# A change to a kernel

A Trainium2 kernel in raw Bass. Each change is traced through the code before it is run; then its result is given, and at the end why.

## The inputs

From the reference program:

~~~python
kernel_name = 'mk_decoder_preln_d2_seqx_r4_78df49'
~~~

The reference program's inputs, by name, type and shape:

~~~text
x: float32 [8, 256, 512]
ctx_2048: float32 [8, 256, 512]
mask_BxS2_ik0: int32 [8, 256]
L0_attn_w_qkv: float32 [1536, 512]
L0_attn_w_out: float32 [512, 512]
L0_attn_w_c1: float32 [128, 512]
L0_attn_w_c2: float32 [1, 128]
L0_xattn_Wq: float32 [512, 512]
L0_xattn_bq: float32 [512]
L0_xattn_Wk: float32 [512, 512]
L0_xattn_bk: float32 [512]
L0_xattn_Wv: float32 [512, 512]
L0_xattn_bv: float32 [512]
L0_xattn_Wo: float32 [512, 512]
L0_xattn_bo: float32 [512]
L0_xattn_ln_gamma: float32 [512]
L0_xattn_ln_beta: float32 [512]
L0_xattn_residual_scale: float32 []
L0_ffn_gate_weight: float32 [64, 512]
L0_ffn_Wg: float32 [64, 352, 512]
L0_ffn_Wu: float32 [64, 352, 512]
L0_ffn_Wd: float32 [64, 512, 352]
L0_ffn_Sg: float32 [704, 512]
L0_ffn_Su: float32 [704, 512]
L0_ffn_Sd: float32 [512, 704]
L1_attn_in_proj_w: float32 [1284, 512]
L1_attn_conv_w: float32 [768, 4]
L1_attn_conv_b: float32 [768]
L1_attn_dt_bias: float32 [4]
L1_attn_A_log: float32 [4]
L1_attn_D: float32 [4]
L1_attn_norm_w: float32 [512]
L1_attn_out_proj_w: float32 [512, 512]
L1_xattn_gamma: float32 []
L1_ffn_Wr: float32 [512, 8]
L1_ffn_br: float32 [8]
L1_ffn_W1: float32 [512, 2048]
L1_ffn_b1: float32 [2048]
L1_ffn_W2: float32 [2048, 512]
L1_ffn_b2: float32 [512]
L1_ffn_A1: float32 [8, 16, 512]
L1_ffn_B1: float32 [8, 2048, 16]
L1_ffn_A2: float32 [8, 16, 2048]
L1_ffn_B2: float32 [8, 512, 16]
~~~

## The kernel

This version passes the check below. Parts that the changes do not touch are left out, as marked.

~~~python
from contextlib import ExitStack
import numpy as np
import concourse.bass as bass
from concourse import mybir
ALU = mybir.AluOpType
ACT = mybir.ActivationFunctionType
AX = mybir.AxisListType
F32 = mybir.dt.float32
U32 = mybir.dt.uint32
I32 = mybir.dt.int32
F32R = mybir.dt.float32r
BF16 = mybir.dt.bfloat16
P = 128
NSEQ, S, D = 8, 256, 512
T = NSEQ * S
NT = S // P
KC = D // P
EPS = 1e-5
HEADS = 16
HD = D // HEADS
HPC = P // HD
WINDOW = 64
QK_SCALE = float(np.float32(HD ** -0.5))
SCORE_CLIP = 50.0
ROOT_HD = float(np.float32(HD ** 0.5))
NEG = -1e30
BAND = S - P + WINDOW
LPAIRS = HEADS // 2
SUM_ONE = float(np.float32(1.0) + np.float32(1e-8))
E, M, TOPK = 64, 352, 6
NG, TG = 8, 3
EPG = E // NG
CAP = 192
MS = 704
MS_CHUNKS = [(m, min(P, MS - m)) for m in range(0, MS, P)]
M_CHUNKS = [(m, min(P, M - m)) for m in range(0, M, P)]
C_TILES = [(0, P), (P, CAP - P)]
SMALL = CAP - P
PRODUCTS = ((0, 0), (0, 1), (1, 0))
DROPPED = 1 << 15
TURN_SEMS = """
stats_ready rstd_ready normed_ready rowsT_psum colsT_ready dve_link pool_link attn_ready out_psum
# ... lines 43 to 49 stand in the diff
wq_in w_hi w_lo slot_a slot_b colsT_lo
""".split()
TURN_SEMS_2 = """
hThi_ready hTlo_ready gu_hi gu_lo sd_hi sd_lo router_psum negmax_router exp_router gate_psum tanh_ready
act_sh_ready ahi_ready alo_ready down_psum shared_ready left_ready place_ready route_ready sel_ready pos_psum slot_ready route_init
hr_in0 hr_in1 xr_in0 xr_in1 so_out0 so_out1 rt_out0 rt_out1
""".split()
TURN_SEMS_3 = """
h_hi_ready h_lo_ready cx_hi_ready cx_lo_ready srec_ready recT_psum rec_ready
xbc_psum xbc_raw_ready conv_ready convtanh_ready xbc_ready z_psum ztanh_ready zs_ready dt_psum
dtabs_ready dtexp_ready dtone_ready dtln_ready dA_ready tri_ready bc_psum decay_psum decay_ready
w_ready xrows_psum xrows_ready xdt_ready y_psum gated_ready sumsq_ready gated_norm
s_psum smin_ready sexp_ready sT_psum sT_act sT_dve ret_psum x_out_ready yk_used
routes_in cx_in cxT_in
# ... lines 64 to 99 left out
def layernorm_stats(dve, sy, src, st, mv, before=None):
    for j in range(NT):
        if before is not None:
            before(j)
        sy.link(dve, "dve_link", dve.bn_stats(st[:, j, :], src[:, j, :]))
        dve.bn_aggr(mv[:, j, :], st[:, j, :]).then_inc(sy["stats_ready"], 1)
def layernorm_apply(dve, sy, k, src, dst, mv, rstd):
    for j in range(NT):
        dve.wait_ge(sy["rstd_ready"], NT * k + j + 1)
        dve.tensor_scalar(dst[:, j, :], src[:, j, :], mv[:, j, 0:1], rstd[:, j:j + 1],
                          ALU.subtract, ALU.mult).then_inc(sy["normed_ready"], 1)
def layernorm_rows(dve, sy, k, src, dst, st, mv, rstd, before=None):
    layernorm_stats(dve, sy, src, st, mv, before)
    layernorm_apply(dve, sy, k, src, dst, mv, rstd)
def rstd_pool(pool, sy, k, mv, ve, rstd, minus_half):
    for j in range(NT):
        pool.wait_ge(sy["stats_ready"], NT * k + j + 1)
        sy.link(pool, "pool_link", pool.tensor_scalar(ve[:, j:j + 1], mv[:, j, 1:2], EPS, None, ALU.add))
        pool.tensor_tensor(rstd[:, j:j + 1], ve[:, j:j + 1], minus_half[:, 0:1], ALU.pow
                           ).then_inc(sy["rstd_ready"], 1)
def transposes_pe(pe, ident, src, bank, j):
    for kc in range(KC):
        ins = pe.transpose(bank[:, kc * P:(kc + 1) * P], src[:, j, kc * P:(kc + 1) * P], ident)
    return ins
def project_pe(pe, out, lhs_of, rhs_of, chunks=KC):
# ... lines 125 to 132 stand in the diff
           "clipped_ready": 2 * LPAIRS, "xprobs_ready": LPAIRS, "xpv_psum": KC, "xrec_ready": 1, "xrecT_psum": 2,
           "xrec_copied": 2, "xattn_ready": 2, "delta_psum": NT, "delta_taken": NT, "clip_bounds": 1, "beta_added": 1}
def due(name, i, k):
    return i * PER_SEQ[name] + k
def shared_weights(nc, ctx):
    shapes = {"w_gate": [P, KC, E], "w_sg": [P, KC, MS], "w_su": [P, KC, MS], "w_sd": [P, len(MS_CHUNKS), D],
              "hr0": [P, NT, D]}
    return {n: ctx.enter_context(nc.sbuf_tensor(n, shape, F32)) for n, shape in shapes.items()}
def phase1(nc, sy, const, dr, held, nseq=NSEQ):
    with ExitStack() as ctx:
        def sb(name, shape, dt=F32):
            return ctx.enter_context(nc.sbuf_tensor(name, shape, dt))
        w_slot = [sb(f"w_slot{b}", [P, KC, 2, D], F32R) for b in range(2)]
# ... lines 146 to 152 stand in the diff
        rs, rs_bo = sb("rs", [P, 1]), sb("rs_bo", [P, D])
        mask_i = sb("mask_i", [P, NT], I32)
        hi = sb("hi", [P, NT])
        x = sb("x", [P, NT, D])
        xn = sb("xn", [P, NT, D])
        hn = sb("hn", [P, NT, D])
        h = sb("h", [P, NT, D])
        hT2 = [sb(f"hT_{part}", [P, KC, S], F32R) for part in ("hi", "lo")]
        oT = sb("oT", [P, KC, S])
        ctxT = sb("ctxT", [P, KC, S])
        arena = sb("arena", [P, 4096])
        qk_raw = arena[:, 0:2 * KC * S].rearrange("p (c s) -> p c s", c=2 * KC)
        wmask = arena[:, 2048:2048 + P + BAND]
# ... lines 166 to 171 stand in the diff
        smin, ssum = sb("lmin", [P, LPAIRS, 2, 2]), sb("lsums", [P, KC, NT, HPC])
# ... lines 173 to 178 stand in the diff
        ident, bank, bank_pair = const["ident"], const["bank"], const["bank_pair"]
        last = nseq - 1
        Q, K, V, XQ = range(4)
        flat = {n: held[n][:].rearrange("p a b -> p (a b)") for n in ("w_sg", "w_su", "w_sd")}
        NP = KC * D
        def raw_piece(u, n):
            if u < XQ:
                return flat[("w_sg", "w_su", "w_sd")[u]][:, n * D:(n + 1) * D]
            return (flat["w_sg"][:, NP:NP + D], flat["w_su"][:, NP:NP + D], flat["w_sd"][:, NP:NP + D],
                    flat["w_sd"][:, NP + D:NP + 2 * D])[n]
        def split_done(u, n):
            return KC * u + n + 1
        def stored(u):
            return 16 * (u // 2 + 1)
        def loaded(u, i):
            if u in (Q, V):
                return 32 + 80 * (i - 1) + (16 if u == Q else 80)
            return 32 + 32 * (i - 1) + (16 if u == K else 32)
# ... lines 197 to 201 left out
            return 4 * i + (3 if i < last else 2)
        def norm_out(i):
            return norm_delta(i) + 1
        def normed_in(i):
            return 0 if i == 0 else NT * (3 * i - 1)
        def normed_attn(i):
            return NT * (3 * i + 1)
        def normed_out(i):
            return NT * (3 * i + (3 if i < last else 2))
        def turned_in(i):
            return NT * 2 * i
        def turned_attn(i):
            return NT * (2 * i + 1)
        def key_bank(i, c):
# ... lines 216 to 222 stand in the diff
            def load_x(i):
                sp.dma_start(xn[:], dr["x"][i]).then_inc(sy["x_in"], 16)
            def load_ctx(i):
                sp.dma_start(ctxT[:], dr["ctxT"][i]).then_inc(sy["ctx_in"], 16)
                sp.dma_start(mask_i[:], dr["mask"][i]).then_inc(sy["mask_in"], 16)
            def store(i):
                sp.wait_ge(sy["normed_ready"], normed_out(i) + NT)
                sp.dma_start(dr["normed_rows"][i].rearrange("(t p) d -> p t d", p=P), h[:]).then_inc(sy["rows_out"], 16)
                sp.dma_start(dr["mid"][i], x[:]).then_inc(sy["rows_out"], 16)
            def load_raw(u, n, end, sem):
                first = raw_piece(u, n)
                sp.dma_start(first if end == n + 1 else flat[("w_sg", "w_su", "w_sd")[u]][:, n * D:end * D],
                             dr["w_units"][:, u, n * D:end * D]).then_inc(sy[sem], 16)
            def store_unit(u):
                sp.wait_ge(sy["w_lo"], split_done(u, KC - 1))
                sp.dma_start(dr["w_split"][u], w_slot[u % 2][:].bitcast(F32)).then_inc(sy[f"slot_{'ab'[u % 2]}"], 16)
            def load_unit(u, n=0, end=KC):
                sp.dma_start(w_slot[u % 2][:, n:end].bitcast(F32), dr["w_split"][u, :, n:end]
# ... lines 241 to 247 stand in the diff
            sp.dma_start(wmask, dr["wmask"]).then_inc(sy["w1_in"], 16)
            load_ctx(0)
            store_unit(Q)
            for n in range(KC):
                load_raw(XQ, n, n + 1, "w1b_in")
            for dst, src in ((rs, "rs"), (bk, "bk"), (bq, "bq"), (w_x["k"], "w_xk"), (w_x["v"], "w_xv"),
                             (w_out, "w_out"), (rows_bc, "rows_bc"), (w_x["o"], "w_xo")):
                sp.dma_start(dst[:], dr[src]).then_inc(sy["w1b_in"], 16)
            sp.dma_start(held["w_gate"][:], dr["w_gate"]).then_inc(sy["shared_in"], 16)
            for i in range(nseq):
                if i == 0:
                    for u in (K, V, XQ):
                        store_unit(u)
                else:
                    for n in range(KC):
                        sp.wait_ge(sy["qk_proj"], due("qk_proj", i, n + 1))
                        load_unit(V, n, n + 1)
                    store(i - 1)
                    sp.wait_ge(sy["qk_proj"], due("qk_proj", i, 2 * KC))
                    load_unit(XQ)
                if i < last:
                    sp.wait_ge(sy["v_psum"], due("v_psum", i, NT))
                    if i == 0:
                        sp.wait_ge(sy["slot_a"], stored(V))
                    load_unit(Q)
# ... lines 273 to 280 left out
                    load_unit(K)
# ... lines 282 to 298 left out
        def _(pool):
            rstd_pool(pool, sy, norm_in(0), mv, ve, rstd, const["minus_half"])
            pool.memset(probs[:, :, :, P:P + WINDOW], 0.0).then_inc(sy["init1"], 1)
            sy.link(pool, "init1_link", pool.memset(one_hot[:], 0.0))
            pool.memset(one_hot[:, 0, KC:HD], SUM_ONE)
            for c in range(KC):
                pool.memset(one_hot[:, c, c:c + 1], SUM_ONE)
            sy.link(pool, "init1_link", pool.memset(spread[:], 0.0))
            pool.affine_select(out=spread[:].rearrange("p c (r d) -> p c r d", r=HPC),
                               in_=spread[:].rearrange("p c (r d) -> p c r d", r=HPC),
                               compare_op=ALU.not_equal, fill=1.0, base=0,
                               pattern=[[-1, KC], [-HD, HPC], [0, HD]], channel_multiplier=1
                               ).then_inc(sy["init1"], 1)
            pool.wait_ge(sy["w1_in"], n_early * 16)
# ... lines 313 to 325 stand in the diff
                sy.link(pool, "pool_link", pool.tensor_scalar(hi[:], hi[:], 0.5, None, ALU.is_gt))
                pool.tensor_scalar(hi[:], hi[:], 2 * SCORE_CLIP * ROOT_HD, -SCORE_CLIP * ROOT_HD,
                                   ALU.mult, ALU.add).then_inc(sy["clip_bounds"], 1)
                rstd_pool(pool, sy, norm_attn(i), mv, ve, rstd, const["minus_half"])
                if i == 0:
                    pool.wait_ge(sy["w1b_in"], n_late * 16)
                    pool.wait_ge(sy["rs_ready"], 1)
                    pool.tensor_scalar(rs_bo[:], rows_bc[:, 1, :], rs[:, 0:1], None, ALU.mult)
                if i < last:
                    rstd_pool(pool, sy, norm_in(i + 1), mv, ve, rstd, const["minus_half"])
                pool.wait_ge(sy["normed_ready"], normed_attn(i) + NT)
                for j in range(NT):
                    ins = pool.tensor_tensor(x[:, j, :], x[:, j, :], rows_bc[:, 3, :], ALU.add)
                ins.then_inc(sy["beta_added"], 1)
            rstd_pool(pool, sy, norm_delta(last), mv, ve, rstd, const["minus_half"])
            rstd_pool(pool, sy, norm_out(last), mv, ve, rstd, const["minus_half"])
            sy.end_turn(pool, 0, 0, "pool_link")
        @block.scalar
        def _(act):
            def split_hi(u, n):
                if u >= V:
                    act.wait_ge(sy[f"slot_{'ab'[u % 2]}"], stored(u - 2))
                    act.wait_ge(sy["qk_proj"], due("qk_proj", 0, KC * (u - 1)))
                if u == XQ:
                    act.wait_ge(sy["w1b_in"], n_late * 16)
                else:
                    act.wait_ge(sy["wq_in" if u == Q else "w1_in"], 16 if u == Q else n_early * 16)
# ... lines 353 to 364 left out
            def values_copy(i, j):
                act.wait_ge(sy["v_psum"], due("v_psum", i, j + 1))
                act.activation(v[:, j, :], bank(6 + j)[:, :], ACT.Copy).then_inc(sy["v_ready"], 1)
            def copy_recips(i, c):
# ... lines 369 to 371 left out
                act.activation(rec[:, c % 2, :], bank(4 + c % 2)[:, S:2 * S], ACT.Copy
                               ).then_inc(sy["lrec_copied"], 1)
            for n in range(KC):
                split_hi(Q, n)
            cols_copy(turned_in(0))
            act.wait_ge(sy["init1"], 2)
            for i in range(nseq):
                for c in range(2 * KC):
                    act.wait_ge(sy["qk_proj"], due("qk_proj", i, c + 1))
                    act.activation(qk_raw[:, c, :], bank(2 + c % 2)[:, 0:S], ACT.Copy,
                                   scale=-QK_SCALE if c < KC else 1.0).then_inc(sy["qk_raw_ready"], 1)
                    if i == 0:
                        split_hi(K if c < KC else V, c % KC)
                values_copy(i, 0)
                for n in range(LPAIRS):
                    c, r = n // 2, 2 * (n % 2)
                    act.wait_ge(sy["lmin_ready"], due("lmin_ready", i, n + 1))
# ... lines 389 to 405 left out
                if i == 0:
                    act.wait_ge(sy["w1b_in"], n_late * 16)
                    keys_copy(0, 0, KC)
                cols_copy(turned_attn(i))
                for c in range(KC):
                    act.wait_ge(sy["xq_psum"], due("xq_psum", i, c + 1))
                    act.activation(qk[:, c, :], bank(6 + c % 2)[:, 0:S], ACT.Identity, bias=bq[:, c:c + 1]
                                   ).then_inc(sy["xq_ready"], 1)
                for n in range(LPAIRS):
# ... lines 415 to 417 left out
                    if i < last and n in (0, LPAIRS - 1):
                        keys_copy(i + 1, n // (LPAIRS - 1), n // (LPAIRS - 1) + 1)
                if i < last:
                    cols_copy(turned_in(i + 1))
                for half in range(2):
                    act.wait_ge(sy["xrecT_psum"], due("xrecT_psum", i, half + 1))
                    act.activation((cosq, sinq)[half][:].rearrange("p c s -> p (c s)"), bank(half)[:, :], ACT.Copy
# ... lines 425 to 429 left out
        def _(pe):
            def rows_to_cols(src, normed, at):
                for j in range(NT):
                    pe.wait_ge(sy["normed_ready"], normed + j + 1)
                    transposes_pe(pe, ident, src, turned_bank(at, j), j).then_inc(sy["rowsT_psum"], 1)
# ... lines 435 to 441 left out
            def from_columns(out, u, c, first=0, end=3):
                return products(out, lambda p, kc: w_slot[u % 2][:, c, p, kc * P:(kc + 1) * P],
                                lambda p, kc: hT2[p][:, kc, :], ((0, 0), (1, 0), (0, 1)), first, end)
            def weights_in(u, i, n):
                if i == 0:
                    pe.wait_ge(sy["w_lo"], split_done(u, n))
                elif n == KC - 1 or u != V:
                    pe.wait_ge(sy[f"slot_{'ab'[u % 2]}"], loaded(u, i))
            def keys(i, chunks):
                for c in chunks:
                    if i == 0 and c >= 2:
                        pe.wait_ge(sy["xk_ready"], due("xk_ready", i, c - 1))
                    if i >= 1 and c == 1:
                        pe.wait_ge(sy["xk_ready"], due("xk_ready", i, 1))
                    if i >= 1 and c >= 2:
                        pe.wait_ge(sy["colsT_lo"], turned_in(i) + NT)
# ... lines 458 to 482 stand in the diff
                weights_in(V, i, KC - 1)
# ... lines 484 to 490 stand in the diff
                    pe.matmul(bank_pair(2 * (n % 2))[:, k, 0:P + BAND], ident_b[:], wmask_b[:], start=True,
                              stop=True)
                c = n // 2
                for q0, k0, at, width in ((0, 0, 0, P), (P, WINDOW, P, BAND)):
                    for k in range(2):
                        rows = slice((2 * (n % 2) + k) * HD, (2 * (n % 2) + k + 1) * HD)
                        ins = pe.matmul(bank_pair(2 * (n % 2))[:, k, at:at + width], qk[rows, c, q0:q0 + P],
                                        qk[rows, KC + c, k0:k0 + width], start=False, stop=True,
                                        skip_group_check=True)
                ins.then_inc(sy["scores_psum"], 1)
            def turn_probs(i, n):
                pe.wait_ge(sy["probs_ready"], due("probs_ready", i, 2 * n + 2))
                if n >= 1:
                    pe.wait_ge(sy["probsT_ready"], due("probsT_ready", i, n))
                else:
                    pe.wait_ge(sy["v_ready"], due("v_ready", i, NT))
# ... lines 507 to 511 left out
            def local_values(i, c):
# ... lines 513 to 515 left out
                for kt, (at, q0) in enumerate(((0, 0), (S, P))):
                    for r in range(HPC):
                        hh = c * HPC + r
                        n = hh // 2
                        ins = pe.matmul(bank(4 + c % 2)[r * HD:(r + 1) * HD, q0:S], v[:, kt, hh * HD:(hh + 1) * HD],
                                        probsT[:, n % 3, hh % 2, at:at + S - q0], start=(kt == 0), stop=(kt == 1),
                                        tile_position=(0, r * HD), skip_group_check=True)
# ... lines 523 to 532 left out
            def cross_scores(i, n):
                if n >= 2:
                    pe.wait_ge(sy["clipped_ready"], due("clipped_ready", i, 2 * (n - 1)))
                for kt in range(NT):
                    for k in range(2):
                        rows = slice((2 * (n % 2) + k) * HD, (2 * (n % 2) + k + 1) * HD)
                        ins = pe.matmul(bank_pair(2 * (n % 2))[:, k, kt * S:(kt + 1) * S],
                                        xkT[rows, n // 2, kt * P:(kt + 1) * P], qk[rows, n // 2, :],
                                        start=True, stop=True)
                ins.then_inc(sy["xs_psum"], 1)
            def cross_heads(i, c):
                pe.wait_ge(sy["xprobs_ready"], due("xprobs_ready", i, 2 * c + 2))
                for kt in range(NT):
                    for r in range(HPC):
                        hh = c * HPC + r
                        pe.matmul(bank(4 + c // 2)[r * HD:(r + 1) * HD, (c % 2) * S:(c % 2 + 1) * S],
                                  xv[:, kt, hh * HD:(hh + 1) * HD], xprobs[:, (hh // 2) % 4, kt, hh % 2, :],
                                  start=(kt == 0), stop=(kt == NT - 1), tile_position=(0, r * HD),
                                  skip_group_check=True)
                for kt in range(NT):
                    for r in range(HPC):
                        hh = c * HPC + r
                        ins = pe.matmul(bank(6)[r * HD:(r + 1) * HD, 0:S], one_hot[:, c, :],
                                        xprobs[:, (hh // 2) % 4, kt, hh % 2, :], start=(c == 0 and kt == 0),
                                        stop=(c == KC - 1 and kt == NT - 1), tile_position=(0, r * HD),
# ... lines 558 to 560 left out
            for i in range(nseq):
# ... lines 562 to 565 left out
                if i == 0:
                    values(i, 0)
                for n in range(LPAIRS + 4):
                    if n < LPAIRS:
                        scores(i, n)
                    if n == 1:
                        values(i, 1)
                    if 2 <= n < LPAIRS + 2:
# ... lines 574 to 577 left out
                if i == 0:
                    pe.wait_ge(sy["w1b_in"], n_late * 16)
# ... lines 580 to 591 left out
                weights_in(XQ, i, KC - 1)
                for c in range(2):
                    from_columns(bank(6 + c)[:, 0:S], XQ, c, 0, 2)
                pe.wait_ge(sy["colsT_lo"], turned_attn(i) + NT)
                for c in range(2):
                    from_columns(bank(6 + c)[:, 0:S], XQ, c, 2, 3).then_inc(sy["xq_psum"], 1)
                for c in range(2, KC):
                    pe.wait_ge(sy["xq_ready"], due("xq_ready", i, c - 1))
                    from_columns(bank(6 + c % 2)[:, 0:S], XQ, c).then_inc(sy["xq_psum"], 1)
                pe.wait_ge(sy["xq_ready"], due("xq_ready", i, KC))
                pe.wait_ge(sy["xv_ready"], due("xv_ready", i, NT))
                for n in range(LPAIRS + 2):
                    if n < LPAIRS:
# ... lines 605 to 608 left out
                    if i < last and n == LPAIRS + 1:
# ... lines 610 to 612 left out
                pe.wait_ge(sy["clipped_ready"], due("clipped_ready", i, 2 * LPAIRS))
                if i < last:
                    rows_to_cols(hn, normed_in(i + 1), turned_in(i + 1))
                pe.wait_ge(sy["xrec_ready"], due("xrec_ready", i, 1))
                for c in range(KC):
                    ins = pe.matmul(bank(c // 2)[:, (c % 2) * S:(c % 2 + 1) * S], spread[:, c, :], xrec,
                                    start=True, stop=True)
                    if c % 2:
                        ins.then_inc(sy["xrecT_psum"], 1)
                if i < last:
                    keys(i + 1, range(2, KC))
                pe.wait_ge(sy["xattn_ready"], due("xattn_ready", i, 2))
                for j in range(NT):
                    project_pe(pe, bank(6 + j)[:, :], lambda kc: oT[:, kc, j * P:(j + 1) * P],
                               lambda kc: w_x["o"][:, kc, :]).then_inc(sy["delta_psum"], 1)
            sy.end_turn(pe, 0, 0)
        @block.vector
# ... lines 630 to 640 stand in the diff
                dve.bn_aggr(mv[:, j, :], st[:, j, :]).then_inc(sy["stats_ready"], 1)
            def delta(i, j):
                dve.wait_ge(sy["delta_psum"], due("delta_psum", i, j + 1))
                dve.scalar_tensor_tensor(out=h[:, j, :], in0=bank(6 + j)[:, :], scalar=rs[:, 0:1], in1=rs_bo[:],
                                         op0=ALU.mult, op1=ALU.add).then_inc(sy["delta_taken"], 1)
                dve.wait_ge(sy["delta_taken"], due("delta_taken", i, j + 1))
                stats(j, h)
            def centred(i, j):
                dve.wait_ge(sy["stats_ready"], NT * norm_delta(i) + j + 1)
                ln(dve.scalar_tensor_tensor(out=h[:, j, :], in0=h[:, j, :], scalar=mv[:, j, 0:1],
                                            in1=rows_bc[:, 2, :], op0=ALU.subtract, op1=ALU.mult))
            def add_delta(i, j):
                dve.wait_ge(sy["rstd_ready"], NT * norm_delta(i) + j + 1)
                dve.wait_ge(sy["beta_added"], due("beta_added", i, 1))
                ln(dve.scalar_tensor_tensor(out=x[:, j, :], in0=h[:, j, :], scalar=rstd[:, j:j + 1],
                                            in1=x[:, j, :], op0=ALU.mult, op1=ALU.add))
                stats(j, x)
            def recips(i, c):
                dve.wait_ge(sy["probs_ready"], due("probs_ready", i, HPC * (c + 1)))
# ... lines 660 to 662 left out
                dve.tensor_copy(recb[:, c % 2, :].rearrange("p (t r d) -> p t r d", t=NT, r=HPC),
                                ssum[:, c].unsqueeze(3).broadcast_to([P, NT, HPC, HD])
                                ).then_inc(sy["lrec_ready"], 1)
            def divide(i, c):
                dve.wait_ge(sy["lrec_copied"], due("lrec_copied", i, c + 1))
                dve.tensor_tensor(oT[:, c, :], bank(4 + c % 2)[:, 0:S], rec[:, c % 2, :], ALU.mult
# ... lines 669 to 674 left out
            def split_lo(u, n):
                dve.wait_ge(sy["w_hi"], split_done(u, n))
                dve.tensor_tensor(w_slot[u % 2][:, n, 1, :], raw_piece(u, n), w_slot[u % 2][:, n, 0, :].bitcast(F32),
                                  ALU.subtract).then_inc(sy["w_lo"], 1)
# ... lines 679 to 681 left out
                    dve.wait_ge(sy["colsT_ready"], at + j + 1)
                    dve.tensor_tensor(hT2[1][:, :, cols], turned_bank(at, j)[:, :].rearrange("p (c t) -> p c t", c=KC),
                                      hT2[0][:, :, cols].bitcast(F32), ALU.subtract).then_inc(sy["colsT_lo"], 1)
            dve.wait_ge(sy["x_in"], 16)
            layernorm_rows(dve, sy, norm_in(0), xn, hn, st, mv, rstd)
            for n in range(KC):
                split_lo(Q, n)
            cols_lo(turned_in(0))
            ln(dve.tensor_copy(ident_b[:], ident))
            dve.wait_ge(sy["w1_in"], n_early * 16)
            ln(dve.tensor_copy(wmask_b[:], wmask))
            for i in range(nseq):
                if i >= 1:
                    for j in range(NT):
# ... lines 696 to 711 stand in the diff
                        dve.tensor_reduce(smin[:, n, 0, :], pair[:, :, 0:P], AX.X, ALU.min)
                        dve.tensor_reduce(smin[:, n, 1, :], pair[:, :, P:P + BAND], AX.X, ALU.min
                                          ).then_inc(sy["lmin_ready"], 1)
                    if n >= 2:
                        m = n - 2
                        dve.wait_ge(sy["probsT_psum"], due("probsT_psum", i, m + 1))
                        if m >= 3:
                            dve.wait_ge(sy["pv_psum"], due("pv_psum", i, (m - 3) // 2 + 1))
                        dve.tensor_copy(probsT[:, m % 3], bank_pair(6)[:, :, 0:P + S]
                                        ).then_inc(sy["probsT_ready"], 1)
                    if n >= 3 and n % 2 == 1:
                        recips(i, (n - 3) // 2)
                    if i == 0 and 3 <= n < 3 + KC:
                        split_lo(XQ, n - 3)
# ... lines 726 to 729 left out
                if i == 0:
                    dve.wait_ge(sy["w1b_in"], n_late * 16)
# ... lines 732 to 737 left out
                layernorm_apply(dve, sy, norm_attn(i), x, h, mv, rstd)
# ... lines 739 to 743 left out
                if i < last:
                    dve.wait_ge(sy["x_in"], (i + 2) * 16)
                    layernorm_rows(dve, sy, norm_in(i + 1), xn, hn, st, mv, rstd)
                dve.wait_ge(sy["clip_bounds"], due("clip_bounds", i, 1))
                for n in range(LPAIRS):
# ... lines 749 to 759 left out
                for half in range(2):
                    dve.wait_ge(sy["xrec_copied"], due("xrec_copied", i, half + 1))
                    dve.tensor_tensor(oT[:, 2 * half:2 * half + 2, :].rearrange("p c s -> p (c s)"),
                                      bank(4 + half)[:, :], (cosq, sinq)[half][:].rearrange("p c s -> p (c s)"),
# ... lines 764 to 768 left out
            for j in range(NT):
                add_delta(last, j)
            layernorm_apply(dve, sy, norm_out(last), x, h, mv, rstd)
            sy.end_turn(dve, 0, 0, "dve_link")
def shared_expert(nc, sy, const, dr, held, nseq=NSEQ):
    with ExitStack() as ctx:
        def sb(name, shape, dt=F32):
            return ctx.enter_context(nc.sbuf_tensor(name, shape, dt))
# ... lines 777 to 810 left out
        zeros = sb("zeros", [P, E * CAP // P], I32)
        last_c, last_i = sb("last_c", [E, 1]), sb("last_i", [E, 1], I32)
        ident, bank = const["ident"], const["bank"]
# ... lines 814 to 869 left out
        def _(pool):
# ... lines 871 to 890 left out
            pool.memset(zeros[:], 0).then_inc(sy["zeros_set"], 1)
            pool.wait_ge(sy["zeros_set"], 1)
            pool.dma_start(dr["slot_token"].rearrange("(p c) o -> p (c o)", p=P), zeros[:]
# ... lines 894 to 1037 left out
        def _(dve):
            def ln(ins):
                sy.link(dve, "dve_link", ins)
# ... lines 1041 to 1074 left out
            def groups(s):
                dve.wait_ge(sy["exp_router"], NT * (s + 1))
                ln(dve.reciprocal(rrec[:], rsum[:]))
                ln(dve.tensor_tensor(sc[:], ex[:], rrec[:].unsqueeze(2).broadcast_to([P, NT, E]), ALU.mult))
# ... lines 1079 to 1087 left out
                ln(dve.tensor_tensor(geq[:].rearrange("p j g k -> p j k g"),
                                     iota8.unsqueeze(1).unsqueeze(1).broadcast_to([P, NT, TG, NG]),
                                     gidxf[:, :, 0:TG].unsqueeze(3).broadcast_to([P, NT, TG, NG]), ALU.is_equal))
                ln(dve.tensor_reduce(gmask[:], geq[:], AX.X, ALU.add))
                dve.tensor_tensor(tsc[:].rearrange("p j (g e) -> p (j g) e", g=NG),
                                  sc[:].rearrange("p j (g e) -> p (j g) e", g=NG),
                                  gmask[:].rearrange("p j g -> p (j g)").unsqueeze(2).broadcast_to([P, NT * NG, EPG]),
                                  ALU.mult).then_inc(sy["left_ready"], 1)
            def experts(s):
# ... lines 1097 to 1108 left out
                ln(dve.tensor_tensor(eeq[:].rearrange("p j e k -> p j k e"),
                                     iota64.unsqueeze(1).unsqueeze(1).broadcast_to([P, NT, TOPK, E]),
                                     eidxf[:, :, 0:TOPK].unsqueeze(3).broadcast_to([P, NT, TOPK, E]), ALU.is_equal))
                dve.tensor_reduce(sel[:], eeq[:], AX.X, ALU.add).then_inc(sy["sel_ready"], 1)
            def slots_of_experts(s):
# ... lines 1114 to 1117 left out
                ln(dve.tensor_tensor(pos[:], places, carry[:].unsqueeze(1).broadcast_to([P, NT, E]), ALU.add))
                ln(dve.tensor_tensor(carry[:], carry[:], counted, ALU.add))
                ln(dve.tensor_scalar(taken[:], pos[:], float(CAP - 1), float(DROPPED), ALU.is_ge, ALU.mult))
                ln(dve.scalar_tensor_tensor(out=pos[:], in0=pos[:], scalar=float(CAP - 1),
                                            in1=ebase[:].unsqueeze(1).broadcast_to([P, NT, E]),
                                            op0=ALU.min, op1=ALU.add))
                dve.tensor_tensor(pos[:], pos[:], taken[:], ALU.add).then_inc(sy["place_ready"], 1)
            def slots(s):
                dve.wait_ge(sy["place_ready"], s + 1)
                ln(dve.tensor_tensor(junk[:], eeq[:].rearrange("p j e k -> p j k e"),
                                     pos[:].unsqueeze(2).broadcast_to([P, NT, TOPK, E]), ALU.mult))
# ... lines 1129 to 1169 left out
def phase2(nc, sy, const, dr, next_weights):
    with ExitStack() as ctx:
        def sb(name, shape, dt=F32):
            return ctx.enter_context(nc.sbuf_tensor(name, shape, dt))
# ... lines 1174 to 1186 left out
        ident, bank = const["ident"], const["bank"]
# ... lines 1188 to 1202 left out
        def _(sp):
# ... lines 1204 to 1230 left out
            for dst, src in next_weights:
                sp.dma_start(dst, src).then_inc(sy["w3_in"], 16)
# ... lines 1233 to 1418 left out
LD_SCALE = float(np.float32(1.0) / np.sqrt(np.float32(LD)))
# ... lines 1420 to 1436 left out
def mixers(nc, sy, const, dr, tiles, nseq=NSEQ):
    with ExitStack() as ctx:
        def sb(name, shape, dt=F32):
            return ctx.enter_context(nc.sbuf_tensor(name, shape, dt))
# ... lines 1441 to 1460 left out
        st, mv = two("st3", [P, NT, 6]), two("mv3", [P, NT, 2])
        ve, rstd = two("ve3", [P, NT]), two("rstd3", [P, NT])
        def view(at, *shape):
            n = int(np.prod(shape))
# ... lines 1465 to 1477 left out
        ident, bank, bank_pair = const["ident"], const["bank"], const["bank_pair"]
# ... lines 1479 to 1545 left out
        def _(pool):
# ... lines 1547 to 1566 left out
            def norm(s, count):
                rstd_pool(pool, sy, count, mv[s % 2], ve[s % 2], rstd[s % 2], const["minus_half"])
            def triangles(k):
# ... lines 1570 to 1573 left out
                for m, (src, t) in enumerate(((tri_gt[:], 0), (tri_gt[:], 1), (tri_le[:, P:2 * P], 1))):
                    at = (b * NT + t) * MH + hd
                    ins = pool.tensor_scalar(trid[b][:, hd, m, :], src, dts[:, 9, at:at + 1], None, ALU.mult)
# ... lines 1577 to 1954 left out
        def _(dve):
            def ln(ins):
                sy.link(dve, "dve_link", ins)
# ... lines 1958 to 1970 left out
            def stats(s, j, src):
                ln(dve.bn_stats(st[s % 2][:, j, :], src[:, j, :]))
                dve.bn_aggr(mv[s % 2][:, j, :], st[s % 2][:, j, :]).then_inc(sy["stats_ready"], 1)
            def apply(s, j, src, count):
                b = s % 2
                dve.wait_ge(sy["rstd_ready"], NT * count + j + 1)
                dve.tensor_scalar(h[b][:, j, :], src[:, j, :], mv[b][:, j, 0:1], rstd[b][:, j:j + 1],
# ... lines 1978 to 1983 left out
            def time_steps(at, end, first, last):
# ... lines 1985 to 1990 left out
                ln(dve.tensor_tensor(grouped(v), grouped(DT[:, at:end]),
                                     dt_bias.unsqueeze(1).broadcast_to([P, groups, MH]), ALU.add))
# ... lines 1993 to 2005 left out
                dve.tensor_tensor(grouped(da), grouped(dt), neg_a[:].unsqueeze(1).broadcast_to([P, groups, MH]),
# ... lines 2007 to 2078 left out
            def recips(s, g):
# ... lines 2080 to 2082 left out
                dve.tensor_copy(y[b][:, g, :].rearrange("p (l r d) -> p l r d", l=4, r=HPT),
                                ssum[b][:, g].unsqueeze(3).broadcast_to([P, 4, HPT, LD])).then_inc(sy["srec_ready"], 1)
# ... lines 2085 to 2184 left out
def lora_ffn(nc, sy, const, dr, norms, nseq=NSEQ):
    with ExitStack() as ctx:
        def sb(name, shape, dt=F32):
            return ctx.enter_context(nc.sbuf_tensor(name, shape, dt))
# ... lines 2189 to 2204 left out
        st, mv = sb("st4", [P, NT, 6]), sb("mv4", [P, NT, 2])
        ve, rstd = sb("ve4", [P, NT]), sb("rstd4", [P, NT])
# ... lines 2207 to 2210 left out
        ident, bank = const["ident"], const["bank"]
# ... lines 2212 to 2230 left out
        def _(sp):
# ... lines 2232 to 2242 left out
            for dst, src in ((fixed_raw, "w_fixed"), (br[:], "br_bc"), (bias1[:], "bias1"),
                             (bias2_bc[:], "bias2_bc")):
                sp.dma_start(dst, dr[src]).then_inc(sy["f_fixed_in"], 16)
# ... lines 2246 to 2270 left out
        def _(pool):
            pool.iota(erow[:], pattern=[[1, LE], [0, LR]], base=0, channel_multiplier=0,
                      allow_small_or_imprecise_dtypes=True).then_inc(sy["f_init"], 1)
            rstd_pool(pool, sy, norms, mv, ve, rstd, const["minus_half"])
            for g in range(last):
                s, f = g // FC, g % FC
                if f == 4 and s + 1 < nseq:
                    rstd_pool(pool, sy, norms + s + 1, mv, ve, rstd, const["minus_half"])
# ... lines 2279 to 2466 left out
        def _(dve):
            def ln(ins):
                sy.link(dve, "dve_link", ins)
            def stats(s):
                dve.wait_ge(sy["f_x_in"], 16 * (s + 1))
                layernorm_stats(dve, sy, xin, st, mv)
# ... lines 2473 to 2546 left out
            layernorm_apply(dve, sy, norms, xin, xin, mv, rstd)
# ... lines 2548 to 2560 left out
            for g in range(last + LAG + 1):
# ... lines 2562 to 2576 left out
                if s + 1 < nseq:
                    if f == 3:
                        stats(s + 1)
                    if f == 4:
                        layernorm_apply(dve, sy, norms + s + 1, xin, xin, mv, rstd)
# ... lines 2582 to 2595 left out
    psum = ctx.enter_context(nc.psum_tensor("psum", [P, 8, 512], F32))
# ... lines 2597 to 2617 left out
        sy = Sync(nc, ctx)
# ... lines 2619 to 2633 left out
        dr["mixed"] = nc.dram_tensor("mixed", [NSEQ, P, NT, D], F32).ap()
        with ExitStack() as held:
            tiles, loads = mixer_weights(nc, held, dr)
            if 2 in phases:
                phase2(nc, sy, const, dr, loads)
            if 3 in phases:
                mixers(nc, sy, const, dr, tiles, nseq)
        if 3 in phases:
            lora_ffn(nc, sy, const, dr, 2 * nseq, nseq)
def cols_layout(w):
    o, i = w.shape
    return w.T.reshape(i // P, P, o).transpose(1, 0, 2)
def host_layout(a):
    a = {k: np.asarray(v) for k, v in a.items()}
# ... lines 2648 to 2656 stand in the diff
    bc = lambda v: np.broadcast_to(v.reshape(1, -1), (P, v.size))
    tokens = lambda t: t.reshape(NSEQ, NT, P, -1).transpose(0, 2, 1, 3)
    w_q, w_k, w_v = (cols_layout(w) for w in np.split(a["L0_attn_w_qkv"], 3))
    pieces = lambda w: w.reshape(P, KC, KC, P).transpose(0, 2, 1, 3)
    units = np.stack([w.reshape(P, KC * D) for w in (pieces(w_q), pieces(w_k), w_v,
                                                     pieces(cols_layout(a["L0_xattn_Wq"])))], 1)
    d = {
        "x": tokens(a["x"]),
        "ctxT": a["ctx_2048"].transpose(0, 2, 1).reshape(NSEQ, KC, P, S).transpose(0, 2, 1, 3),
        "mask": a["mask_BxS2_ik0"].reshape(NSEQ, NT, P).transpose(0, 2, 1),
# ... lines 2667 to 2673 stand in the diff
        "rs": np.broadcast_to(a["L0_xattn_residual_scale"].reshape(1, 1), (P, 1)),
    }
    small = np.zeros((P, 64), np.float32)
    small[:, 0:24] = a["L1_attn_conv_w"].reshape(NXBC, P, CONV).transpose(1, 0, 2).reshape(P, -1)
    small[:, 24:30] = a["L1_attn_conv_b"].reshape(NXBC, P).T
    small[:, 32:36], small[:, 36:40], small[:, 40:44] = a["L1_attn_dt_bias"], a["L1_attn_A_log"], a["L1_attn_D"]
    small[:, 44] = a["L1_xattn_gamma"]
    small[:, 48:48 + KC] = a["L1_attn_norm_w"].reshape(KC, P).T
    d |= {
        "w_gu": np.stack([a["L0_ffn_W" + n].transpose(0, 2, 1).reshape(E, KC, P, M).transpose(0, 2, 1, 3)
                          for n in "gu"], 2),
        "w_d": a["L0_ffn_Wd"].transpose(0, 2, 1),
        "ctx": tokens(a["ctx_2048"]), "small": small, "bias1": a["L1_ffn_b1"].reshape(FC, P).T,
        "w_in": cols_layout(a["L1_attn_in_proj_w"]), "w_mo": cols_layout(a["L1_attn_out_proj_w"]),
        "bias2_bc": bc(a["L1_ffn_b2"]),
        "br_bc": bc(a["L1_ffn_br"]),
        "w_fixed": np.concatenate([cols_layout(a["L1_ffn_A1"].reshape(LE * LR, D)).reshape(P, -1),
                                   a["L1_ffn_B2"].transpose(0, 2, 1).reshape(LE * LR, D),
                                   cols_layout(a["L1_ffn_Wr"].T).reshape(P, -1)], 1),
        "w_up": np.concatenate([cols_layout(a["L1_ffn_W1"].T).reshape(P, KC, FC, P).transpose(2, 0, 1, 3).reshape(FC, P, D),
                                a["L1_ffn_B1"].transpose(0, 2, 1).reshape(LE * LR, FC, P).transpose(1, 0, 2),
                                cols_layout(a["L1_ffn_A2"].reshape(LE * LR, F)).transpose(1, 0, 2)], 2),
        "w2": cols_layout(a["L1_ffn_W2"].T).transpose(1, 0, 2),
# ... lines 2697 to 2699 left out
    return {k: np.ascontiguousarray(v) for k, v in d.items()}
# ... lines 2701 to 2711 left out
~~~

## The check

Each version is built for the chip and then run in the instruction-level simulator with its race detector on. The run must end, and the outputs must be finite and agree with the reference within bounds. A version can fail by a data race, a semaphore race, a deadlock, NaN or inf, wrong values, a read of memory that it has not written, or a refusal by the build. The simulator fills memory that was never written with NaN and refuses most reads of bytes that still belong to an earlier tile.

## Change 1, to the kernel above

~~~diff
--- before.py
+++ after.py
@@ -43,7 +43,7 @@
 resid_ready
 """.split()
 TURN_SEMS_1 = """
-beta_added qk_proj qk_raw_ready rope_cos_ready rot_psum rope_ready v_psum v_ready scores_psum lmin_ready
+beta_added qk_proj qk_raw_ready rope_cos_ready rope_ready v_psum v_ready scores_psum lmin_ready
 probs_ready probsT_psum probsT_ready pv_psum lrec_ready lrecT_psum lrec_copied xk_psum xk_ready xv_psum
 xv_ready xq_psum xq_ready xs_psum clipped_ready xprobs_ready xpv_psum xrec_ready xrecT_psum xrec_copied
 xattn_ready delta_psum delta_taken clip_bounds rs_ready shared_in init1 x_in ctx_in mask_in rows_out
@@ -125,8 +125,8 @@
     for kc in range(chunks):
         ins = pe.matmul(out, lhs_of(kc), rhs_of(kc), start=(kc == 0), stop=(kc == chunks - 1))
     return ins
-PER_SEQ = {"qk_proj": 2 * KC, "qk_raw_ready": 2 * KC, "rope_cos_ready": 2 * KC, "rot_psum": 2 * KC,
-           "rope_ready": 2 * KC, "v_psum": NT, "v_ready": NT, "scores_psum": LPAIRS, "lmin_ready": LPAIRS,
+PER_SEQ = {"qk_proj": 2 * KC, "qk_raw_ready": 2 * KC, "rope_cos_ready": KC,
+           "rope_ready": KC, "v_psum": NT, "v_ready": NT, "scores_psum": LPAIRS, "lmin_ready": LPAIRS,
            "probs_ready": 2 * LPAIRS, "probsT_psum": LPAIRS, "probsT_ready": LPAIRS, "pv_psum": KC, "lrec_ready": KC,
            "lrecT_psum": KC, "lrec_copied": KC, "attn_ready": KC, "out_psum": NT, "resid_ready": NT, "xk_psum": KC,
            "xk_ready": KC, "xv_psum": NT, "xv_ready": NT, "xq_psum": KC, "xq_ready": KC, "xs_psum": LPAIRS,
@@ -146,7 +146,6 @@
         w_out = sb("w_out", [P, KC, D])
         w_x = {n: sb(f"w_x{n}", [P, KC, D]) for n in "kvo"}
         cosT, sinT = sb("cosT", [P, S]), sb("sinT", [P, S])
-        rot = sb("rot", [P, P])
         wmask_b, ident_b = sb("wmask_b", [P, P + BAND], BF16), sb("ident_b", [P, P], BF16)
         bq, bk = sb("bq", [P, KC]), sb("bk", [P, KC])
         rows_bc = sb("rows_bc", [P, 4, D])
@@ -166,6 +165,7 @@
         qk = sb("qk", [P, 2 * KC, S])
         xkT = sb("xkT", [P, KC, S])
         cosq, sinq = sb("cosq", [P, 2, S]), sb("sinq", [P, 2, S])
+        swap = [p ^ 1 for p in range(HD)]
         v, xv = sb("v", [P, NT, D]), sb("xv", [P, NT, D])
         probs = sb("probs", [P, 3, 2, P + S])
         probsT = arena[:, 0:3 * 2 * (P + S)].rearrange("p (b k s) -> p b k s", b=3, k=2)
@@ -173,6 +173,7 @@
         xprobs = arena[:].rearrange("p (b t k s) -> p b t k s", b=4, t=NT, k=2)
         one_hot, spread = sb("one_hot", [P, KC, HD]), sb("spread", [P, KC, P])
         rec, recb = sb("rec", [P, 2, S]), sb("recb", [P, 2, S])
+        cosq2 = [cosq, rec]
         xrec = recb[:, 0, :]
         st, mv = sb("st", [P, NT, 6]), sb("mv", [P, NT, 2])
         ve, rstd = sb("ve", [P, NT]), sb("rstd", [P, NT])
@@ -216,7 +217,7 @@
             return bank(7 if i >= 1 and c < 2 else 2 + c % 2)
         def turned_bank(at, j):
             return bank(2 + j if at and at % (2 * NT) == 0 else j)
-        n_early, n_late = 6, KC + 8
+        n_early, n_late = 5, KC + 8
         block = ctx.enter_context(nc.Block())
         @block.sync
         def _(sp):
@@ -241,7 +242,7 @@
                              ).then_inc(sy[f"slot_{'ab'[u % 2]}"], 16)
             load_x(0)
             load_raw(Q, 0, KC, "wq_in")
-            for dst, src in ((cosT, "cosT"), (sinT, "sinT"), (rot, "rot")):
+            for dst, src in ((cosT, "cosT"), (sinT, "sinT")):
                 sp.dma_start(dst[:], dr[src]).then_inc(sy["w1_in"], 16)
             load_raw(K, 0, KC, "w1_in")
             load_raw(V, 0, KC, "w1_in")
@@ -313,13 +314,14 @@
             for i in range(nseq):
                 if i >= 1:
                     rstd_pool(pool, sy, norm_delta(i - 1), mv, ve, rstd, const["minus_half"])
-                for c in range(2 * KC):
-                    pool.wait_ge(sy["qk_raw_ready"], due("qk_raw_ready", i, c + 1))
-                    if c >= 2:
-                        pool.wait_ge(sy["rope_ready"], due("rope_ready", i, c - 1))
-                    pool.tensor_tensor(cosq[:, c % 2, :], qk_raw[:, c, :], cosT[:], ALU.mult
+                for n in range(KC):
+                    pool.wait_ge(sy["qk_raw_ready"], due("qk_raw_ready", i, 2 * n + 2))
+                    if n >= 2:
+                        pool.wait_ge(sy["rope_ready"], due("rope_ready", i, n - 1))
+                    pool.tensor_tensor(cosq2[n % 2][:], qk_raw[:, 2 * n:2 * n + 2, :],
+                                       cosT[:].unsqueeze(1).broadcast_to([P, 2, S]), ALU.mult
                                        ).then_inc(sy["rope_cos_ready"], 1)
-                    if c == 3 and i >= 1:
+                    if n == 1 and i >= 1:
                         rstd_pool(pool, sy, norm_out(i - 1), mv, ve, rstd, const["minus_half"])
                 pool.wait_ge(sy["mask_in"], (i + 1) * 16)
                 sy.link(pool, "pool_link", pool.tensor_copy(hi[:], mask_i[:]))
@@ -458,25 +460,13 @@
                     project_pe(pe, key_bank(i, c)[:, 0:S], lambda kc: w_x["k"][:, kc, c * P:(c + 1) * P],
                                lambda kc: ctxT[:, kc, :]).then_inc(sy["xk_psum"], 1)
             def queries_keys(i):
-                for n in range(KC + 1):
-                    for c in (2 * n, 2 * n + 1):
-                        if c < 2 * KC:
-                            if c >= 2:
-                                pe.wait_ge(sy["qk_raw_ready"], due("qk_raw_ready", i, c - 1))
-                            weights_in(Q if c < KC else K, i, c % KC)
-                            from_columns(bank(2 + c % 2)[:, 0:S], Q if c < KC else K, c % KC
-                                         ).then_inc(sy["qk_proj"], 1)
-                    if i == 0 and n == 1:
-                        pe.wait_ge(sy["w1_in"], n_early * 16)
-                    if n == KC and i >= 1:
-                        values(i, 0)
-                    for c in (2 * n - 2, 2 * n - 1):
-                        if c >= 0:
-                            pe.wait_ge(sy["qk_raw_ready"], due("qk_raw_ready", i, c + 1))
-                            if c >= 2:
-                                pe.wait_ge(sy["rope_ready"], due("rope_ready", i, c - 1))
-                            pe.matmul(bank(4 + c % 2)[:, 0:S], rot[:], qk_raw[:, c, :], start=True,
-                                      stop=True).then_inc(sy["rot_psum"], 1)
+                for c in range(2 * KC):
+                    if c >= 2:
+                        pe.wait_ge(sy["qk_raw_ready"], due("qk_raw_ready", i, c - 1))
+                    weights_in(Q if c < KC else K, i, c % KC)
+                    from_columns(bank(2 + c % 2)[:, 0:S], Q if c < KC else K, c % KC).then_inc(sy["qk_proj"], 1)
+                if i >= 1:
+                    values(i, 0)
             def values(i, j):
                 if i >= 1:
                     pe.wait_ge(sy["delta_taken"], due("delta_taken", i - 1, j + 1))
@@ -484,7 +474,7 @@
                 products(bank(6 + j)[:, :], lambda p, kc: hT2[p][:, kc, j * P:(j + 1) * P],
                          lambda p, kc: w_slot[0][:, kc, p, :], PRODUCTS).then_inc(sy["v_psum"], 1)
             def scores(i, n):
-                pe.wait_ge(sy["rope_ready"], due("rope_ready", i, KC + n // 2 + 1))
+                pe.wait_ge(sy["rope_ready"], due("rope_ready", i, (KC + n // 2) // 2 + 1))
                 if n >= 2:
                     pe.wait_ge(sy["probs_ready"], due("probs_ready", i, 2 * (n - 1)))
                 for k in range(2):
@@ -630,11 +620,14 @@
         def _(dve):
             def ln(ins):
                 sy.link(dve, "dve_link", ins)
-            def rope(i, c):
-                dve.wait_ge(sy["rot_psum"], due("rot_psum", i, c + 1))
-                ln(dve.tensor_tensor(sinq[:, c % 2, :], bank(4 + c % 2)[:, 0:S], sinT[:], ALU.mult))
-                dve.wait_ge(sy["rope_cos_ready"], due("rope_cos_ready", i, c + 1))
-                dve.tensor_tensor(qk[:, c, :], cosq[:, c % 2, :], sinq[:, c % 2, :], ALU.add
+            def rope(i, n):
+                dve.wait_ge(sy["qk_raw_ready"], due("qk_raw_ready", i, 2 * n + 2))
+                if n:
+                    dve.wait_ge(sy["rope_ready"], due("rope_ready", i, n))
+                ln(dve.stream_shuffle(sinq[:], qk_raw[:, 2 * n:2 * n + 2, :], swap))
+                ln(dve.tensor_tensor(sinq[:], sinq[:], sinT[:].unsqueeze(1).broadcast_to([P, 2, S]), ALU.mult))
+                dve.wait_ge(sy["rope_cos_ready"], due("rope_cos_ready", i, n + 1))
+                dve.tensor_tensor(qk[:, 2 * n:2 * n + 2, :], cosq2[n % 2][:], sinq[:], ALU.add
                                   ).then_inc(sy["rope_ready"], 1)
             def stats(j, src):
                 ln(dve.bn_stats(st[:, j, :], src[:, j, :]))
@@ -696,16 +689,17 @@
                         delta(i - 1, j)
                     for j in range(NT):
                         centred(i - 1, j)
-                for c in range(2 * KC):
-                    rope(i, c)
+                for n in range(KC):
+                    rope(i, n)
                     if i == 0:
-                        split_lo(K if c < KC else V, c % KC)
-                    if i >= 1:
-                        if c < NT:
-                            add_delta(i - 1, c)
-                        if c == 3:
-                            layernorm_apply(dve, sy, norm_out(i - 1), x, h, mv, rstd)
+                        for c in (2 * n, 2 * n + 1):
+                            split_lo(K if c < KC else V, c % KC)
+                    if i >= 1 and n == 0:
+                        for j in range(NT):
+                            add_delta(i - 1, j)
                 for n in range(LPAIRS + 2):
+                    if n == 2 and i >= 1:
+                        layernorm_apply(dve, sy, norm_out(i - 1), x, h, mv, rstd)
                     if n < LPAIRS:
                         dve.wait_ge(sy["scores_psum"], due("scores_psum", i, n + 1))
                         pair = bank_pair(2 * (n % 2))
@@ -2648,9 +2642,7 @@
     inv = (1.0 / np.power(np.float32(10000.0), np.arange(0, HD, 2, dtype=np.float32) / np.float32(HD))).astype(np.float32)
     freqs = np.outer(np.arange(S, dtype=np.float32), inv).astype(np.float32)
     emb = np.concatenate([freqs, freqs], -1)
-    rot = np.zeros((P, P), np.float32)
-    for i in range(0, P, 2):
-        rot[i + 1, i], rot[i, i + 1] = -1.0, 1.0
+    turn = np.where(np.arange(HD) % 2 == 0, np.float32(-1.0), np.float32(1.0))[:, None]
     q, k = np.arange(P)[:, None], np.arange(P)[None, :]
     k1 = np.arange(WINDOW, S)[None, :]
     keep = np.concatenate([(q >= k) & (q - k < WINDOW), (q + P >= k1) & (q + P - k1 < WINDOW)], 1)
@@ -2667,7 +2659,7 @@
         "w_units": units, "w_out": cols_layout(a["L0_attn_w_out"]),
         "w_gate": cols_layout(a["L0_ffn_gate_weight"]),
         "w_sg": cols_layout(a["L0_ffn_Sg"]), "w_su": cols_layout(a["L0_ffn_Su"]), "w_sd": a["L0_ffn_Sd"].T,
-        "cosT": np.tile(np.cos(emb).T, (HPC, 1)), "sinT": np.tile(np.sin(emb).T, (HPC, 1)), "rot": rot,
+        "cosT": np.tile(np.cos(emb).T, (HPC, 1)), "sinT": np.tile(turn * np.sin(emb).T, (HPC, 1)),
         "wmask": np.where(keep, 0.0, -NEG).astype(np.float32),
         "bq": a["L0_xattn_bq"].reshape(KC, P).T, "bk": a["L0_xattn_bk"].reshape(KC, P).T,
         "rows_bc": np.stack([bc(a["L0_xattn_" + n]) for n in ("bv", "bo", "ln_gamma", "ln_beta")], 1),
~~~

### Trace

1. Hunks in order.
   - Semaphore list and `PER_SEQ`: `rot_psum` goes. `rope_cos_ready` and `rope_ready` drop from 8 to 4 per sequence.
   - Buffers: `rot` goes, `swap` (32 entries, p^1) comes, and `cosq2 = [cosq, rec]`.
   - `n_early` goes from 6 to 5, and the `rot` load goes.
   - Pool: cosine products by pairs of chunks, [P,2,256].
   - PE `queries_keys`: rot matmuls in banks 4/5 go, together with their waits. `values(i, 0)` comes after all eight projections.
   - `scores`: new `rope_ready` count.
   - DVE `rope`: shuffle, multiply by `sinT`, add, per pair.
   - DVE loop: `split_lo` pairs. Both `add_delta` calls follow rope(0), and `layernorm_apply` for `norm_out(i-1)` moves to n == 2 of the scores loop.
   - Host: signed `sinT`, no `rot`.

2. `n_early`: the `w1_in` loads are cosT, sinT, K, V, wmask, so 5. The old list had rot as a sixth. The count agrees. The removed PE wait on `w1_in` guarded `rot`. PE's use of `wmask_b` and `ident_b` follows `rope_ready`, and DVE incremented that after both copies, each through `ln`. Nothing is lost there.

3. Is the sign right? The old matmul gave out[m] = sum rot[k,m]·x[k], so out[even i] = -x[i+1] and out[i+1] = x[i]. The new form shuffles by p^1 and multiplies by `turn` = -1 on even rows and +1 on odd. `turn` is [32,1] against sin(emb).T [32,256], tiled four times. The values match. HD = 32 makes each head one 32-partition quadrant, and the swap stays inside it. The permutation is its own inverse, so the direction of the mask is immaterial.

4. Operands of `stream_shuffle`: fp32 SBUF to SBUF, both starting at partition 0, 512 elements each side. The Trainium skill describes STREAM_SHUFFLE as a 32-way permute at 1× rate. The Pool `tensor_tensor` shapes are [P,2,256] against a broadcast cosT, and `rec` is [P,2,S], the same shape as `cosq`. Pool touches no PSUM here.

5. Reuse of `sinq`: rope(1) overwrites all of it while rope(0)'s add may be reading. `dve.wait_ge(sy["rope_ready"], due("rope_ready", i, n))` with n = 1 needs rope(0) complete. For n = 0 and i >= 1 the last reader is the cross multiply. PE waits for `xattn_ready` before delta projection, then projects, ACT copies, and `qk_raw_ready` 8i+2 admits DVE. Ordered.

6. Reuse of `cosq` and `rec` by Pool: n = 2 waits for `rope_ready` 4i+1, freeing cosq, and n = 3 waits for 4i+2, freeing rec. At n = 1 of the next sequence, the divide that read `rec` precedes `xattn_ready` on DVE, and the same chain through PE and ACT leads to `qk_raw_ready` 8i+4. In the other direction, ACT's copy into `rec` follows the recips that DVE makes after rope(3). The inner waits of `copy_recips` are left out, but the later `lrec_ready` stage lies behind DVE's rope reads.

7. Could the moved `layernorm_apply` deadlock? In sequence i, SP loads V's four pieces first, then `store(i - 1)` waits for the normed rows. DVE reaches n == 2 after `scores_psum` for n = 0 and 1. Those need V only, which is already issued. XQ is loaded after the store and is used after the local loop. Pool's `rstd_pool(norm_out(i-1))` sits after its n = 1 product, and the statistics come after rope(0), which needs only product 0. No cycle. `mv` and `rstd` are not rewritten before n == 2 in the printed lines, and the order of `normed_ready` increments is unchanged: out(i-1), then attn(i).

8. `scores` counts: head pair n reads K chunk 4 + n//2, in rope pair (4 + n//2)//2. For n = 0..3 the wait is 4i+3 (pair 2, chunks 4 and 5). For n = 4..7 it is 4i+4. Reads of `qk` are covered.

9. What about the output banks of `scores`? `bank_pair(2 * (n % 2))` gives banks 0/1 for n = 0 and banks 2/3 for n = 1. Banks 2/3 also hold the last projections: c = 6 in bank 2, c = 7 in bank 3, read by ACT in `act.activation(qk_raw[:, c, :], bank(2 + c % 2)[:, 0:S], ...)`, which raises `qk_raw_ready` to 8i+7 and 8i+8.
   The old PE stream had `pe.wait_ge(sy["qk_raw_ready"], due("qk_raw_ready", i, c + 1))` with c = 7 before its last rot matmul, so 8i+8 was met before any scores. That wait was removed.

10. Waits left on PE before scores(i, 1): the last projection waits for `qk_raw_ready` 8i+6. scores(i, 0) and scores(i, 1) both wait for `rope_ready` 4i+3. rope(2) itself waited for `qk_raw_ready` 8i+6 and Pool product 2, which also needs 8i+6. The `probs_ready` wait starts only at n >= 2. None implies 8i+7 or 8i+8.

11. Does `values(i, 0)` close it? For i = 0, `weights_in(V, 0, 3)` waits for `w_lo` = `split_done(2, 3)` = 12. DVE raises it in `split_lo` after rope(3), and rope(3) waited for `qk_raw_ready` 8. Sequence 0 is ordered.
    For i = 1 it waits for `delta_taken` of sequence 0, raised before rope begins, and for `slot_a` at `loaded(V, 1)` = 112. SP issued those pieces after `qk_proj` 9 to 12, the Q chunks. Neither depends on ACT's copies of c = 6, 7.

12. Other routes: the `v_ready` wait, which would follow ACT past those copies, stands in `turn_probs`, called later than scores(i, 1). The loop prints `scores(i, n)` first and `values(i, 1)` after it. The body of `products` is left out, but it receives only operands and flags. So for i = 1 the matmul with `start=True` into banks 2 and 3 is unordered with ACT's reads of c = 6 and 7. The skill's PSUM page makes TensorE-write against ScalarE-read in one bank × quadrant a collision, to be semaphore-guarded.

13. Would timing hide it? rope(2) and V's products usually outlast two short ACT copies, so values may come out right. That is no ordering; a detector of unordered accesses finds the pair. Remaining places: `qk_raw` against `probsT` in the arena is safe, since DVE writes `probsT` after waiting for all four `rope_cos_ready`. Banks 4/5 merely lose a user.

14. Weighing: arithmetic, counts and buffer reuse hold. The lost `qk_raw_ready` 8i+8 wait leaves banks 2/3 open from sequence 1 on every schedule. The forecast is a data race there, PE scores(1, 1) against ACT's copies of chunks 6 and 7. The residual doubt is whether the timing gap conceals it from the detector.

Verdict before the run: it fails with a data race (chance of passing: 14 in 100).

### Result

The version failed with a data race.

~~~text
PsumBankConflict: PSUM bank conflict (core 0): PE WRITE(psum) and the earlier Activation READ(psum) both use PSUM bank 2, partitions 0-31, and nothing orders them: the earlier instruction is Activation instruction #97 and engine PE is only synchronized with Activation instructions through #96.
Prior Instruction I-915 : ACT Activation wait:S[qk_proj]>=15 out=[dt.float32@arena_set+1536:[[4096, 128], [1, 256]]] in=[dt.float32@psum_set+1024:[[4096, 128], [1, 256]], 0, 1, 0] func=ActivationFunctionType.Copy  update:S[qk_raw_ready]++1
Current Instruction I-2439 :  PE Matmult wait:S[rope_ready]>=7 out=[dt.float32@psum_set+1024:[[4096, 128], [1, 320]]] in=[dt.bfloat16@wmask_b_set:[[320, 128], [1, 320]], dt.bfloat16@ident_b_set:[[128, 128], [1, 128]]] start_tensor_calc=True stop_tensor_calc=True tile_size=(128, 128) tile_position=(0, 0) 
~~~

## Trying a fix

Step 9, with steps 10 to 12, found this fault. `qk_proj` 15 marks ACT's copy of chunk 6 from bank 2 in sequence 1; `rope_ready` 7 is the mask matmul of scores(1, 1). PE needs `qk_raw_ready` 8i+8 again, covering bank 3 too.

~~~diff
--- before.py
+++ after.py
@@ -468,4 +468,5 @@
                 if i >= 1:
                     values(i, 0)
+                pe.wait_ge(sy["qk_raw_ready"], due("qk_raw_ready", i, 2 * KC))
             def values(i, j):
                 if i >= 1:
~~~

The wait ends `queries_keys`, after all eight projections and, from sequence 1 on, `values(i, 0)`, so ACT can reach its eighth copy without any later PE work. The count is 8i+8, the whole of a sequence, and covers banks 2 and 3 before every scores call. No memory or semaphore is added. The traced buffer orders and the moved norm look sound; the left-out lines could still hide a later fault, which is the main doubt. Chance of passing: 87 in 100.

The patched version passed the check.

The patched version passed; it was not run on a chip. The patch cures the fault: PE now waits for all eight ACT copies before any scores, in bank 3 as well as bank 2, as the kernel did before the change. It gives up a possible overlap of `scores(i, 0)`, which writes banks 0 and 1, with the last copies. The rest of the change stays, and no other place to mend shows in the printed lines.

## Why change 1 failed

A quadrant of a PSUM bank may be rewritten by one engine only after another engine's last read of that bank and quadrant is known to be done. The Trainium skill's PSUM page asks for a semaphore guard per bank and quadrant: on a chip an overlap raises `PSUM_COLLISION` and can corrupt the read, and an earlier matmul would overwrite unread projections. Before the change, the wait for `due("qk_raw_ready", i, c + 1)` ahead of the rot matmul at c = 7 protected these banks.

The trace in hindsight. The forecast was right. Step 9 decided it by listing the wait that left with the rot matmuls; steps 10 to 12 showed that nothing left on PE replaces it from sequence 1 on. The result settles step 13's doubt: the checker objects to the missing order whatever the timing. The message names only the bank 2 pair; by the printed lines bank 3 with c = 7 was open in the same way, and the patched version's wait covers both. Step 12 leaned on the left-out body of `products`, and step 6 on the left-out waits of `copy_recips`. The run of the patched version showed no second fault.

To carry over. When a block of an engine's code is removed, list the waits inside it and find which later accesses of that engine relied on them, also to memory that the removed block did not write: here the wait stood before a matmul into bank 5 and guarded banks 2 and 3. Check a later sequence as well as the first, since first-pass waits such as `w_lo` can hide the gap.
